# A change to a kernel

A Trainium2 kernel in Tile for eight cores. Each change is traced through the code before it is run; then its result is given, and at the end why.

## The inputs

From the reference program:

~~~python
kernel_name = 'mk_conv_seq_d2_conv_nchw128_bf2295'
~~~

The reference program's inputs, by name, type and shape, before any split over the cores:

~~~text
x: bfloat16 [4, 128, 64, 64]
L0_conv_Wq: bfloat16 [128, 128]
L0_conv_bq: bfloat16 [128]
L0_conv_Wk: bfloat16 [128, 128]
L0_conv_bk: bfloat16 [128]
L0_conv_Wv: bfloat16 [128, 128]
L0_conv_bv: bfloat16 [128]
L0_conv_Wo: bfloat16 [128, 128]
L0_conv_bo: bfloat16 [128]
L0_conv_gamma: bfloat16 [128]
L0_conv_beta: bfloat16 [128]
L1_conv_conv_spatial_w: bfloat16 [128, 128, 3, 3]
L1_conv_conv_spatial_b: bfloat16 [128]
L1_conv_conv_spectral_w: bfloat16 [256, 256, 1, 1]
L1_conv_conv_spectral_b: bfloat16 [256]
L1_conv_in_proj_w: bfloat16 [512, 128]
L1_conv_conv1d_w: bfloat16 [256, 1, 4]
L1_conv_conv1d_b: bfloat16 [256]
L1_conv_x_proj_w: bfloat16 [40, 256]
L1_conv_dt_proj_w: bfloat16 [256, 8]
L1_conv_dt_proj_b: bfloat16 [256]
L1_conv_A_log: bfloat16 [256, 16]
L1_conv_D: bfloat16 [256]
L1_conv_out_proj_w: bfloat16 [128, 256]
~~~

## The kernel

This version passes the check below.

~~~python
import numpy as np
import ml_dtypes
import concourse.bass as bass
import concourse.tile as tile
from concourse import mybir
F32 = mybir.dt.float32
BF16 = mybir.dt.bfloat16
AF = mybir.ActivationFunctionType
OP = mybir.AluOpType
GROUPS = [list(range(8))]
NTOK = 4096
LENS = [256, 512, 512, 512, 512, 512, 512, 256, 256, 256]
STARTS = [sum(LENS[:i]) for i in range(len(LENS))]
NCH = len(LENS)
TM = max(LENS)
HM = TM // 2
NQ = NTOK // 2
THR = 60.0
RG = 4
SENT = .2
DVE_DRIVE = (0,)
E = mybir.EngineType
ORDERED = {E.PE, E.Activation, E.DVE, E.Pool}
NH = 4
NKB = NTOK // 128
SCALE = 32 ** -0.5
def input_shard_spec():
    return {"x": (("core_a", "core_b"), None, None, None)}
def _constants():
    hk = np.zeros(64)
    for w in range(1, 64, 2):
        hk[w] = 1.0 / np.tan(np.pi * w / 64) / 32
    i = np.arange(64)
    hm = hk[(i[None, :] - i[:, None]) % 64]
    hr = hk[(i[None, :] + i[:, None]) % 64]
    rr = ((i[None, :] + i[:, None]) % 64 == 0).astype(np.float64)
    z = np.zeros((64, 64))
    same = np.block([[hm, z], [z, hm]])
    mir_h = np.block([[z, hr], [hr, z]])
    mir_r = np.block([[z, rr], [rr, z]])
    ident = np.eye(128)
    ones0 = np.zeros((128, 128))
    ones0[0] = 1.0
    delta = np.zeros((128, 128))
    delta[0, 0] = 1.0
    delta[1, :64] = -hk
    heads = np.kron(np.eye(4), np.ones((32, 32)))
    ones = np.ones((128, 128))
    cst = np.stack([ident, same, mir_h, mir_r, ones0, delta, heads, ones], axis=1)
    return cst.astype(ml_dtypes.bfloat16)
def kernel(tc, ins, outs):
    nc = tc.nc
    out = outs[0]
    pid = nc.partition_id()
    half = pid % 2
    pair = pid // 2
    nc.scalar.preload_act_table_set("natural_log_exp_and_others")
    cst_dram = nc.inline_tensor(_constants(), name="csts")
    ones512_dram = nc.inline_tensor(
        np.concatenate([np.ones((1, 512)), np.zeros((127, 512))]).astype(ml_dtypes.bfloat16), name="ones512")
    from contextlib import ExitStack
    with ExitStack() as es:
        cpool = es.enter_context(tc.sbuf_pool(name="consts", bufs=1))
        dpool = es.enter_context(tc.tile_pool(name="dram", bufs=2, space=bass.MemoryType.DRAM))
        wpool = es.enter_context(tc.sbuf_pool(name="work", bufs=2))
        spool_cm = tc.sbuf_pool(name="setup", bufs=1)
        spool = spool_cm.__enter__()
        ps_s = es.enter_context(tc.psum_pool(name="ps_s", bufs=2))
        ps_pv = es.enter_context(tc.psum_pool(name="ps_pv", bufs=1))
        ps_y = es.enter_context(tc.psum_pool(name="ps_y", bufs=1))
        ps_o = es.enter_context(tc.psum_pool(name="ps_o", bufs=2))
        def const(shape, dt, name):
            return cpool.tile(shape, dt, name=name, tag=name)
        def psum(name, dt=F32, n=512):
            return ps_o.tile([128, n], dt, name=name, tag="o")
        x_flat = ins["x"][0].rearrange("c h w -> c (h w)")
        wqkvo = const([128, 4, 128], BF16, "wqkvo")
        bqk = const([128, 2], BF16, "bqk")
        bqf = const([128, 2], F32, "bqf")
        for i, nm in enumerate("qk"):
            nc.scalar.dma_start(out=wqkvo[:, i, :], in_=ins[f"L0_conv_W{nm}"][:, :])
            nc.scalar.dma_start(out=bqk[:, i:i + 1], in_=ins[f"L0_conv_b{nm}"].rearrange("(p o) -> p o", o=1))
        nc.scalar.dma_start(out=wqkvo[:, 2, :], in_=ins["L0_conv_Wv"][:, :])
        nc.vector.tensor_copy(bqf[:], bqk[:])
        xb = spool.tile([128, NTOK], BF16, name="xb", tag="xb", bufs=1)
        for i in range(4):
            nc.sync.dma_start(out=xb[:, i * 1024:(i + 1) * 1024], in_=x_flat[:, i * 1024:(i + 1) * 1024])
        xq = const([128, NQ], BF16, "xq")
        for st_, ln in zip(STARTS, LENS):
            nc.gpsimd.dma_start(out=xq[:, st_ // 2:(st_ + ln) // 2], in_=x_flat[:, bass.ds(half * (ln // 2) + st_, ln // 2)])
        nc.sync.dma_start(out=wqkvo[:, 3, :], in_=ins["L0_conv_Wo"][:, :])
        csts = const([128, 8, 128], BF16, "cst_sb")
        nc.sync.dma_start(out=csts[:], in_=cst_dram[:])
        ident, m_same, m_mirh, m_mirr, ones0, delta, m_heads, m_ones = (csts[:, i, :] for i in range(8))
        ones512 = const([128, 512], BF16, "ones512_sb")
        nc.sync.dma_start(out=ones512[:], in_=ones512_dram[:])
        vecs = const([128, 16], BF16, "vecs")
        vecf = const([128, 16], F32, "vecf")
        nc.gpsimd.memset(vecs[:], 0.0)
        col = lambda ap: ap.rearrange("(p o) -> p o", o=1)
        VQ, VK, VV, VG, VB, VSB, VBR, VBI, VDT, VD, VCO, VCX = range(12)
        for i, nm in ((VV, "L0_conv_bv"), (VG, "L0_conv_gamma"), (VB, "L0_conv_beta"), (VSB, "L1_conv_conv_spatial_b")):
            nc.sync.dma_start(out=vecs[:, i:i + 1], in_=col(ins[nm][:]))
        dyn = lambda ap, h: ap[bass.ds(h * 128, 128)]
        other = 1 - half
        nc.sync.dma_start(out=vecs[:, VDT:VDT + 1], in_=col(dyn(ins["L1_conv_dt_proj_b"], half)))
        nc.sync.dma_start(out=vecs[:, VD:VD + 1], in_=col(dyn(ins["L1_conv_D"], half)))
        nc.vector.tensor_copy(vecf[:], vecs[:])
        kt = const([128, NTOK], BF16, "kt")
        v = const([128, NKB, NH, 33], BF16, "v")
        qt = const([128, NQ], BF16, "qt")
        qmb = [const([128, NH, HM], BF16, f"qm{k}") for k in range(2)]
        qm = lambda k: qmb[k % 2][:, :, 0:LENS[k] // 2]
        nc.vector.memset(qmb[0][:], 0.0)
        nc.vector.memset(v[:, :, :, 32:33], 1.0)
        nc.gpsimd.memset(qmb[1][:], 0.0)
        def qproj(a, b):
            pq = psum("pq")
            nc.tensor.matmul(pq[:, 0:b - a], lhsT=wqkvo[:, 0, :], rhs=xq[:, a:b], start=True, stop=True)
            nc.vector.tensor_scalar(out=qt[:, a:b], in0=pq[:, 0:b - a], scalar1=bqf[:, 0:1], scalar2=None, op0=OP.add)
        def qmask(k, eng):
            a, b = STARTS[k] // 2, (STARTS[k] + LENS[k]) // 2
            for h in range(NH):
                eng.tensor_copy(qm(k)[32 * h:32 * h + 32, h, :], qt[32 * h:32 * h + 32, a:b])
        qproj(0, LENS[0] // 2)
        qmask(0, nc.vector)
        for i in range(8):
            pk = psum("pk")
            nc.tensor.matmul(pk[:], lhsT=wqkvo[:, 1, :], rhs=xb[:, i * 512:(i + 1) * 512], start=True, stop=True)
            nc.vector.tensor_scalar(out=kt[:, i * 512:(i + 1) * 512], in0=pk[:], scalar1=bqf[:, 1:2], scalar2=None, op0=OP.add)
            pv_ = psum("pvp")
            for b in range(4):
                nc.tensor.matmul(pv_[:, b * 128:(b + 1) * 128], lhsT=xb[:, (4 * i + b) * 128:(4 * i + b + 1) * 128], rhs=wqkvo[:, 2, :], start=True, stop=True)
            nc.scalar.copy(v[:, 4 * i:4 * i + 4, :, 0:32], pv_[:].rearrange("p (b h d) -> p b h d", b=4, h=NH))
        def later_queries():
            edges = [LENS[0] // 2]
            while edges[-1] < NQ:
                edges.append(min(edges[-1] + 512, NQ))
            for a, b in zip(edges[:-1], edges[1:]):
                qproj(a, b)
            qmask(1, nc.gpsimd)
        flag_i = const([128, 1], mybir.dt.int32, "flag_i")
        flag_m = const([128, HM], mybir.dt.uint16, "flag_m")
        oslow = const([128, NQ // 128, 128], BF16, "oslow")
        nc.gpsimd.memset(oslow[:], 0.0)
        def bound():
            q2 = spool.tile([128, NQ], BF16, name="q2", tag="q2", bufs=1)
            nc.vector.tensor_tensor(q2[:], qt[:], qt[:], OP.mult)
            qx = spool.tile([128, 8], F32, name="qx", tag="qx", bufs=1)
            for i in range(NQ // 512):
                pn = psum("pn")
                nc.tensor.matmul(pn[:], lhsT=m_heads, rhs=q2[:, i * 512:(i + 1) * 512], start=True, stop=True)
                nc.vector.reduce_max(qx[:, i:i + 1], pn[:], axis=mybir.AxisListType.X)
            nc.vector.reduce_max(qx[:, 4:5], qx[:, 0:4], axis=mybir.AxisListType.X)
            kx = spool.tile([128, 128], F32, name="kx", tag="kx", bufs=1)
            for i in range(4):
                nc.vector.tensor_reduce(kx[:, 8 + i:9 + i], kt[:, i * 1024:(i + 1) * 1024], axis=mybir.AxisListType.X, op=OP.max, apply_absolute_value=True)
            nc.vector.reduce_max(kx[:, 0:1], kx[:, 8:12], axis=mybir.AxisListType.X)
            k2 = spool.tile([128, 128], BF16, name="k2", tag="k2", bufs=1)
            nc.gpsimd.memset(k2[:], 0.0)
            nc.vector.tensor_tensor(k2[:, 0:1], kx[:, 0:1], kx[:, 0:1], OP.mult)
            pn = psum("pn2", n=128)
            nc.tensor.matmul(pn[:], lhsT=m_heads, rhs=k2[:], start=True, stop=True)
            nc.vector.tensor_scalar(out=kx[:, 1:2], in0=pn[:, 0:1], scalar1=1e15, scalar2=None, op0=OP.min)
            nc.vector.tensor_scalar(out=qx[:, 5:6], in0=qx[:, 4:5], scalar1=1e15, scalar2=kx[:, 1:2], op0=OP.min, op1=OP.mult)
            nc.vector.tensor_scalar(out=k2[:], in0=ident, scalar1=qx[:, 5:6], scalar2=None, op0=OP.mult)
            pm = psum("pm", n=128)
            nc.tensor.matmul(pm[:], lhsT=m_ones, rhs=k2[:], start=True, stop=True)
            nc.vector.reduce_max(kx[:, 2:3], pm[:], axis=mybir.AxisListType.X)
            nc.vector.tensor_scalar(out=flag_i[:], in0=kx[:, 2:3], scalar1=(THR / SCALE) ** 2, scalar2=None, op0=OP.is_gt)
            nc.vector.tensor_scalar(out=flag_m[:], in0=kx[:, 2:3].broadcast_to([128, HM]), scalar1=(THR / SCALE) ** 2, scalar2=None, op0=OP.is_gt)
        def guarded():
            E = mybir.EngineType
            fv = nc.values_load(flag_i[0:1, 0:1], engines=[E.PE, E.Activation, E.DVE], min_val=0, max_val=1)
            with tc.If(fv > 0):
                for k in range(NCH):
                    for qb in range(LENS[k] // 256):
                        blk = STARTS[k] // 256 + qb
                        for h in range(NH):
                            q_ = wpool.tile([128, 128], BF16, name="q_", tag="q_")
                            nc.vector.memset(q_[:], 0.0)
                            nc.vector.tensor_copy(q_[32 * h:32 * h + 32, :], qt[32 * h:32 * h + 32, blk * 128:(blk + 1) * 128])
                            mx = wpool.tile([128, 10], F32, name="mx", tag="mx")
                            for j in range(8):
                                sp = psum("sp")
                                nc.tensor.matmul(sp[:], lhsT=q_[:], rhs=kt[:, j * 512:(j + 1) * 512], start=True, stop=True)
                                nc.vector.reduce_max(mx[:, j:j + 1], sp[:], axis=mybir.AxisListType.X)
                            nc.vector.reduce_max(mx[:, 8:9], mx[:, 0:8], axis=mybir.AxisListType.X)
                            nc.vector.tensor_scalar(out=mx[:, 9:10], in0=mx[:, 8:9], scalar1=-SCALE, scalar2=None, op0=OP.mult)
                            acc = wpool.tile([128, 34], F32, name="acc", tag="acc")
                            nc.vector.memset(acc[:], 0.0)
                            for j in range(8):
                                sp = psum("sp")
                                nc.tensor.matmul(sp[:], lhsT=q_[:], rhs=kt[:, j * 512:(j + 1) * 512], start=True, stop=True)
                                pe_ = wpool.tile([128, 1024], BF16, name="pe_", tag="p", bufs=5)
                                nc.scalar.activation(pe_[:, 0:512], sp[:], AF.Exp, bias=mx[:, 9:10], scale=SCALE)
                                tp = ps_o.tile([128, 4, 128], BF16, name="tp", tag="o")
                                for c in range(4):
                                    nc.tensor.transpose(tp[:, c, :], pe_[:, c * 128:(c + 1) * 128], ident)
                                nc.vector.tensor_copy(pe_[:, 512:1024], tp[:].rearrange("p c k -> p (c k)"))
                                pa = psum("pa", n=64)
                                for c in range(4):
                                    nc.tensor.matmul(pa[:, 0:33], lhsT=pe_[:, 512 + c * 128:512 + (c + 1) * 128], rhs=v[:, 4 * j + c, h, :], start=(c == 0), stop=(c == 3))
                                nc.vector.tensor_tensor(acc[:, 0:33], acc[:, 0:33], pa[:, 0:33], OP.add)
                            nc.vector.reciprocal(acc[:, 33:34], acc[:, 32:33])
                            nc.vector.tensor_scalar(out=oslow[:, blk, 32 * h:32 * h + 32], in0=acc[:, 0:32], scalar1=acc[:, 33:34], scalar2=None, op0=OP.mult)
        later_queries()
        bound()
        def tr(dst, srcs):
            pt = ps_o.tile([128, len(srcs), 128], BF16, name="ptr", tag="o")
            for i, s in enumerate(srcs):
                p_in, f_in = s.shape
                nc.tensor.transpose(pt[0:f_in, i, 0:p_in], s, ident[0:p_in, 0:p_in])
            nc.vector.tensor_copy(dst, pt[0:dst.shape[0], :, 0:dst.shape[2]])
        stg = lambda shape, dt, name: spool.tile(shape, dt, name=name, tag=name, bufs=1)
        crow = const([128, 128], BF16, "crow")
        nc.gpsimd.memset(crow[:], 0.0)
        bor = stg([1, 128], BF16, "bor")
        nc.sync.dma_start(out=bor[:], in_=ins["L0_conv_bo"].rearrange("(o d) -> o d", o=1))
        bvm = stg([128, 128], BF16, "bvm")
        nc.gpsimd.memset(bvm[:], 0.0)
        nc.vector.tensor_copy(bvm[:, 0:1], vecs[:, VV:VV + 1])
        pc = psum("pc", n=128)
        nc.tensor.matmul(pc[:], lhsT=bvm[:], rhs=wqkvo[:, 3, :], start=True, stop=True)
        nc.vector.tensor_tensor(crow[0:1, :], pc[0:1, :], bor[:], OP.add)
        x1 = const([128, 3 + NTOK], BF16, "x1")
        nc.gpsimd.memset(x1[:, 0:3], 0.0)
        yg = const([128, NTOK], BF16, "yg")
        zt = const([128, 32, 3, 128], BF16, "zt")
        state = const([128, 16], F32, "state")
        nc.gpsimd.memset(state[:], 0.0)
        eps = const([128, 1], F32, "eps")
        nc.gpsimd.memset(eps[:], 1e-5)
        steps = []
        pvs, probs = {}, {}
        for k in range(NCH):
            nk = 2 * HM // LENS[k]
            steps += [(k, kb, nk) for kb in range(0, NKB, nk)]
        sc = {}
        def score(g):
            if g >= len(steps):
                return
            k, kb, nk = steps[g]
            hl = LENS[k] // 2
            t = ps_s.tile([128, nk, NH, hl], F32, name="s", tag="s")
            if nk == 1:
                for hh in range(2):
                    nc.tensor.matmul(t[:, 0, 2 * hh:2 * hh + 2, :], lhsT=kt[:, kb * 128:(kb + 1) * 128],
                                     rhs=qm(k)[:, 2 * hh:2 * hh + 2, :], start=True, stop=True)
            else:
                for j in range(nk):
                    nc.tensor.matmul(t[:, j], lhsT=kt[:, (kb + j) * 128:(kb + j + 1) * 128], rhs=qm(k), start=True, stop=True)
            sc[g] = t
        def expo(g):
            k, kb, nk = steps[g]
            p = wpool.tile([128, nk, NH, LENS[k] // 2], BF16, name="p", tag="p", bufs=5)
            nc.scalar.activation(p[:], sc.pop(g)[:], AF.Exp, scale=SCALE)
            probs[g] = p
        def values(g):
            k, kb, nk = steps[g]
            nb = LENS[k] // 256
            if kb == 0:
                pvs[k] = ps_pv.tile([128, nb, NH, 33], F32, name="pv", tag="pv", padded_shape=[128, 2, NH, 33])
            pv, p = pvs[k], probs.pop(g)
            for j in range(nk):
                for qb in range(nb):
                    for h in range(NH):
                        nc.tensor.matmul(pv[:, qb, h, :], lhsT=p[:, j, h, qb * 128:(qb + 1) * 128], rhs=v[:, kb + j, h, :],
                                         start=(kb + j + qb + h == 0), stop=(kb + j == NKB - 1), skip_group_check=True)
        pend = []
        def step(g, i, n):
            expo(g)
            score(g + 2)
            pend.append(g)
            take = 0 if i < 2 else 1 if i < 4 else 2
            if i == n - 1:
                take = len(pend)
            for _ in range(min(take, len(pend))):
                values(pend.pop(0))
        def finish(k, at):
            hl = LENS[k] // 2
            nb = hl // 128
            q0 = STARTS[k] // 2
            wt = lambda shape, dt, name: wpool.tile(shape, dt, name=name, tag=f"{name}{nb}")
            c = {}
            def f0():
                pv = pvs.pop(k)
                rec = wt([128, nb, NH, 1], F32, "rec")
                nc.vector.reciprocal(rec[:], pv[:, :, :, 32:33])
                c["on"] = on = wt([128, nb, NH, 32], BF16, "on")
                nc.vector.tensor_tensor(on[:], pv[:, :, :, 0:32], rec[:].broadcast_to([128, nb, NH, 32]), OP.mult)
                nc.vector.copy_predicated(on[:].rearrange("p b h d -> p (b h d)"), flag_m[:, 0:hl],
                                          oslow[:, q0 // 128:q0 // 128 + nb, :].rearrange("p b c -> p (b c)"))
            def f1():
                c["pt"] = pt = ps_o.tile([128, nb, 128], BF16, name="ptr", tag="o")
                for qb in range(nb):
                    nc.tensor.transpose(pt[:, qb, :], c["on"][:, qb].rearrange("p h d -> p (h d)"), ident)
            def f2():
                c["ot"] = ot = wt([128, nb, 128], BF16, "ot")
                nc.vector.tensor_copy(ot[:], c["pt"][:])
            def f3():
                c["yp"] = yp = psum("yp", n=hl)
                for qb in range(nb):
                    sl = yp[:, qb * 128:(qb + 1) * 128]
                    nc.tensor.matmul(sl, lhsT=c["ot"][:, qb, :], rhs=wqkvo[:, 3, :], start=True, stop=False)
                    nc.tensor.matmul(sl, lhsT=xq[:, q0 + qb * 128:q0 + (qb + 1) * 128], rhs=ident, start=False, stop=False)
                    nc.tensor.matmul(sl, lhsT=ones0, rhs=crow[:], start=False, stop=True)
            def f4():
                st = wt([128, nb, 6], F32, "st")
                c["mv"] = mv = wt([128, nb, 2], F32, "mv")
                for qb in range(nb):
                    nc.vector.bn_stats(st[:, qb, :], c["yp"][:, qb * 128:(qb + 1) * 128])
                for qb in range(nb):
                    nc.vector.bn_aggr(mv[:, qb, :], st[:, qb, :])
            def f5():
                c["rs"] = rs = wt([128, nb, 1], F32, "rs")
                nc.scalar.activation(rs[:], c["mv"][:, :, 1:2], AF.Ln, bias=eps[:])
                nc.scalar.activation(rs[:], rs[:], AF.Exp, scale=-0.5)
            def f6():
                c["xn"] = xn = wt([128, nb, 128], BF16, "xn")
                for qb in range(nb):
                    nc.vector.tensor_scalar(out=xn[:, qb, :], in0=c["yp"][:, qb * 128:(qb + 1) * 128], scalar1=c["mv"][:, qb, 0:1],
                                            scalar2=c["rs"][:, qb, :], op0=OP.subtract, op1=OP.mult)
            def f7():
                c["xt"] = xt = ps_o.tile([128, hl], BF16, name="xt", tag="o")
                for qb in range(nb):
                    nc.tensor.transpose(xt[:, qb * 128:(qb + 1) * 128], c["xn"][:, qb, :], ident)
            def f8():
                c["xo"] = xo = wt([128, hl], BF16, "xo")
                nc.vector.tensor_scalar(out=xo[:], in0=c["xt"][:], scalar1=vecf[:, VG:VG + 1], scalar2=vecf[:, VB:VB + 1], op0=OP.mult, op1=OP.add)
            def f9():
                c["xe"] = xe = wpool.tile([128, 8 * HM], BF16, name="xe", tag="xe", bufs=1)[:, 0:8 * hl].rearrange("p (r f) -> p r f", r=8)
                with tc.collective(replica_groups=GROUPS, shared_outs=[xe], sems=1, stream="x") as cc:
                    (recv,) = cc.sems
                    inc = cc.remote_dma_broadcast_einops(xe, c["xo"][:], remote_sem=recv, repeat="R p f -> S p R f")
                    cc.wait_inc(recv, inc, acquire=[xe])
            def f10():
                t0 = 3 + STARTS[k]
                nc.gpsimd.tensor_copy(x1[:, t0:t0 + 2 * hl], c["xe"].rearrange("p (b j) f -> p b (j f)", j=2)[:, bass.ds(pair, 1), :].squeeze(1))
            for pos, fn in ((.0, f0), (.03, f1), (.05, f2), (.065, f3), (.09, f4), (.145, f5), (.165, f6), (.18, f7), (.20, f8), (.205, f9), (.305, f10)):
                at(pos, fn)
        done = []
        score(0)
        score(1)
        n0 = sum(1 for t in steps if t[0] == 0)
        for g in range(n0):
            step(g, g, n0)
        guarded()
        cw = stg([128, 128 * 9], BF16, "cw")
        nc.sync.dma_start(out=cw[:], in_=ins["L1_conv_conv_spatial_w"].rearrange("o c a b -> o (c a b)"))
        sw = stg([128, 2, 2, 128], BF16, "sw")
        for i in range(2):
            nc.sync.dma_start(out=sw[:, i].rearrange("p a b -> p (a b)"),
                              in_=ins["L1_conv_conv_spectral_w"][i * 128:(i + 1) * 128].rearrange("o c a b -> o (c a b)"))
        ipw = stg([128, 3, 128], BF16, "ipw")
        nc.sync.dma_start(out=ipw[:, 0, :], in_=dyn(ins["L1_conv_in_proj_w"], half))
        nc.sync.dma_start(out=ipw[:, 1, :], in_=dyn(ins["L1_conv_in_proj_w"], other))
        nc.sync.dma_start(out=ipw[:, 2, :], in_=ins["L1_conv_in_proj_w"][bass.ds(half * 128 + 256, 128)])
        c1w = stg([128, 2, 4], BF16, "c1w")
        c1f = stg([128, 2, 4], F32, "c1f")
        cbr = stg([1, 2, 128], BF16, "cbr")
        xpw = stg([40, 2, 128], BF16, "xpw")
        opw = stg([128, 128], BF16, "opw")
        for i, h in enumerate((half, other)):
            nc.sync.dma_start(out=c1w[:, i, :], in_=dyn(ins["L1_conv_conv1d_w"], h).rearrange("d o k -> d (o k)"))
            nc.sync.dma_start(out=cbr[:, i, :], in_=dyn(ins["L1_conv_conv1d_b"], h).rearrange("(o d) -> o d", o=1))
            nc.sync.dma_start(out=xpw[:, i, :], in_=ins["L1_conv_x_proj_w"][:, bass.ds(h * 128, 128)])
        nc.sync.dma_start(out=opw[:], in_=ins["L1_conv_out_proj_w"][:, bass.ds(half * 128, 128)])
        dpw = stg([128, 8], BF16, "dpw")
        nc.sync.dma_start(out=dpw[:], in_=dyn(ins["L1_conv_dt_proj_w"], half))
        alog = stg([128, 16], BF16, "alog")
        nc.sync.dma_start(out=alog[:], in_=dyn(ins["L1_conv_A_log"], half))
        nc.vector.tensor_copy(c1f[:], c1w[:])
        aneg = const([128, 16], F32, "aneg")
        nc.scalar.activation(aneg[:], alog[:], AF.Exp)
        nc.vector.tensor_scalar(out=aneg[:], in0=aneg[:], scalar1=-1.0, scalar2=None, op0=OP.mult)
        comb = stg([128, 4, 128], BF16, "comb")
        w11, w12, w21, w22 = sw[:, 0, 0, :], sw[:, 0, 1, :], sw[:, 1, 0, :], sw[:, 1, 1, :]
        for i, (a, b, op) in enumerate(((w12, w21, OP.subtract), (w12, w21, OP.add), (w11, w22, OP.subtract), (w11, w22, OP.add))):
            nc.vector.tensor_tensor(comb[:, i, :], a, b, op)
        nc.vector.tensor_scalar(out=comb[:, 0, :], in0=comb[:, 0, :], scalar1=0.25, scalar2=None, op0=OP.mult)
        nc.vector.tensor_scalar(out=comb[:, 1, :], in0=comb[:, 1, :], scalar1=-0.25, scalar2=None, op0=OP.mult)
        nc.vector.tensor_scalar(out=comb[:, 2:4, :], in0=comb[:, 2:4, :], scalar1=0.25, scalar2=None, op0=OP.mult)
        cwt = stg([128, 9, 128], BF16, "cwt")
        nc.vector.tensor_scalar(out=cwt[:], in0=cw[:].rearrange("p (c t) -> p t c", t=9), scalar1=0.5, scalar2=None, op0=OP.mult)
        nc.vector.tensor_tensor(cwt[:, 4, :], cwt[:, 4, :], comb[:, 3, :], OP.add)
        convw = const([128, 9, 128], BF16, "convw")
        tr(convw[:, 0:4, :], [cwt[:, i, :] for i in range(4)])
        tr(convw[:, 4:8, :], [cwt[:, i, :] for i in range(4, 8)])
        tr(convw[:, 8:9, :], [cwt[:, 8, :]])
        zw = const([128, 3, 128], BF16, "zw")
        tr(zw[:], [comb[:, i, :] for i in range(3)])
        ipk = stg([128, 2, 4, 128], BF16, "ipk")
        for i in range(2):
            for k in range(4):
                nc.vector.tensor_scalar(out=ipk[:, i, k, :], in0=ipw[:, i, :], scalar1=c1f[:, i, k:k + 1], scalar2=None, op0=OP.mult)
        xcw = const([128, 2, 4, 128], BF16, "xcw")
        for i in range(2):
            tr(xcw[:, i], [ipk[:, i, k, :] for k in range(4)])
        zpw = const([128, 1, 128], BF16, "zpw")
        tr(zpw[:], [ipw[:, 2, :]])
        opt = const([128, 1, 128], BF16, "opt")
        tr(opt[:], [opw[:]])
        xpt = const([128, 2, 128], BF16, "xpt")
        nc.gpsimd.memset(xpt[:], 0.0)
        tr(xpt[:, :, 0:40], [xpw[:, 0, :], xpw[:, 1, :]])
        dpt = const([128, 1, 128], BF16, "dpt")
        nc.gpsimd.memset(dpt[:], 0.0)
        tr(dpt[0:8], [dpw[:]])
        cbrow = const([128, 2, 128], BF16, "cbrow")
        nc.gpsimd.memset(cbrow[:], 0.0)
        nc.vector.tensor_copy(cbrow[0:1], cbr[:])
        diagd = const([128, 128], BF16, "diagd")
        nc.vector.tensor_scalar(out=diagd[:], in0=ident, scalar1=vecf[:, VD:VD + 1], scalar2=None, op0=OP.mult)
        hsb = const([128, 1], F32, "hsb")
        nc.vector.tensor_scalar(out=hsb[:], in0=vecf[:, VSB:VSB + 1], scalar1=0.5, scalar2=None, op0=OP.mult)
        sbrow = const([128, 128], BF16, "sbrow")
        nc.gpsimd.memset(sbrow[:], 0.0)
        for i in range(2):
            nc.sync.dma_start(out=sbrow[i:i + 1, :], in_=ins["L1_conv_conv_spectral_b"][i * 128:(i + 1) * 128].rearrange("(o d) -> o d", o=1))
        nc.vector.tensor_scalar(out=sbrow[0:2, :], in0=sbrow[0:2, :], scalar1=0.5, scalar2=None, op0=OP.mult)
        spool_cm.__exit__(None, None, None)
        mpool = es.enter_context(tc.sbuf_pool(name="mamba", bufs=2, reuse_waits="tile"))
        keep = {}
        def prepare(k, at):
            T = LENS[k]
            base = 3 + STARTS[k]
            mt = lambda shape, dt, name, bufs=1: mpool.tile(shape, dt, name=name, tag=name, bufs=bufs, padded_shape=shape[:-1] + [TM])
            c = keep[k] = {}
            def conv(i, part):
                if part == 0:
                    c["px"] = psum("px", n=T)
                px = c["px"]
                if i == 2:
                    nc.tensor.matmul(px[:], lhsT=zpw[:, 0, :], rhs=x1[:, base:base + T], start=True, stop=True)
                elif part < 4:
                    nc.tensor.matmul(px[:], lhsT=xcw[:, i, part, :], rhs=x1[:, base - 3 + part:base - 3 + part + T], start=(part == 0), stop=False)
                else:
                    nc.tensor.matmul(px[:], lhsT=cbrow[:, i, :], rhs=ones512[:, 0:T], start=False, stop=True)
            def clamp(i):
                if i == 0:
                    c["xm"] = mt([128, 3, T], BF16, "xm")
                nc.vector.tensor_scalar(out=c["xm"][:, i, :], in0=c["px"][:], scalar1=-40.0, scalar2=None, op0=OP.max)
            def silu(i):
                if i == 0:
                    c["sg"] = mt([128, 3, T], F32, "sg")
                    nc.scalar.activation(c["sg"][:], c["xm"][:], AF.Exp, scale=-1.0)
                elif i == 1:
                    nc.scalar.activation(c["sg"][:], c["sg"][:], AF.Ln, bias=1.0)
                else:
                    c["xs"] = mt([128, 3, T], BF16, "xs", 2)
                    nc.scalar.activation(c["xs"][:], c["sg"][:], AF.Exp, scale=-1.0)
            def gate():
                nc.vector.tensor_tensor(c["xs"][:], c["xm"][:], c["xs"][:], OP.mult)
            def xproj():
                c["pd"] = pd = psum("pd", n=T)
                for i in range(2):
                    nc.tensor.matmul(pd[:], lhsT=xpt[:, i, :], rhs=c["xs"][:, i, :], start=(i == 0), stop=(i == 1))
            def xdcopy():
                c["xd"] = xd = mt([128, T], BF16, "xd")
                nc.vector.tensor_copy(xd[:], c["pd"][:])
                c["scr"] = scr = dpool.tile([32, T], BF16, name="scr", tag=f"scr{T}")
                nc.sync.dma_start(out=scr[:], in_=xd[8:40, :])
            def dtproj():
                c["pt"] = psum("pt", n=T)
                nc.tensor.matmul(c["pt"][:], lhsT=dpt[:, 0, :], rhs=c["xd"][:], start=True, stop=True)
            def dtmin():
                c["dtm"] = dtm = mt([128, T], F32, "dtm")
                nc.vector.tensor_scalar(out=dtm[:], in0=c["pt"][:], scalar1=vecf[:, VDT:VDT + 1], scalar2=40.0, op0=OP.add, op1=OP.min)
            def softplus():
                nc.scalar.activation(c["dtm"][:], c["dtm"][:], AF.Exp)
                nc.scalar.activation(c["dtm"][:], c["dtm"][:], AF.Ln, bias=1.0)
            def dtmax():
                c["dt"] = dt = mt([128, T], F32, "dt", 2)
                nc.vector.scalar_tensor_tensor(out=dt[:], in0=c["pt"][:], scalar=vecf[:, VDT:VDT + 1], in1=c["dtm"][:], op0=OP.add, op1=OP.max)
                c["dtx"] = dtx = mt([128, T], BF16, "dtx", 2)
                nc.vector.tensor_tensor(dtx[:], dt[:], c["xs"][:, 0, :], OP.mult)
            def zmul(t_):
                c["pz"] = pz = psum("pz", n=384)
                nc.tensor.matmul(pz[:], lhsT=x1[:, 3 + 128 * t_:3 + 128 * (t_ + 1)], rhs=zw[:].rearrange("p a b -> p (a b)"), start=True, stop=True)
            def zcopy(t_):
                (nc.scalar.copy if k >= NCH - 4 else nc.vector.tensor_copy)(zt[:, t_].rearrange("p a b -> p (a b)"), c["pz"][:])
            for i, p0, pe in ((0, .32, .415), (1, .425, .52), (2, .53, .55)):
                n = 5 if i < 2 else 1
                for part in range(n):
                    at(p0 + (pe - .025 - p0) * part / n, lambda i=i, part=part: conv(i, part))
                at(pe, lambda i=i: clamp(i))
            for i in range(3):
                at(.575 + .03 * i, lambda i=i: silu(i))
            for pos, fn in ((.685, gate), (.70, xproj), (.735, xdcopy), (.745, dtproj), (.775, dtmin), (.80, softplus), (.85, dtmax)):
                at(pos, fn)
            at(.86, lambda: decay_in(k, 0))
            at(.76, lambda: spread(k, 0))
            at(.82, lambda: spread(k, 1))
            at(.975, lambda: drive(k, 0))
            tl = range(STARTS[k] // 128, (STARTS[k] + T) // 128)
            for j, t_ in enumerate(tl):
                at(.86 + .11 * j / len(tl), lambda t_=t_: zmul(t_))
                at(.86 + .11 * (j + .9) / len(tl), lambda t_=t_: zcopy(t_))
        def spread(k, g):
            T = LENS[k]
            c = keep[k]
            for w in range(2):
                t_ = mpool.tile([128, 4, T], BF16, name=f"bc{w}", tag=f"bc{w}", bufs=3, padded_shape=[128, 4, TM])
                nc.sync.dma_start(out=t_[:], in_=c["scr"][w * 16 + 4 * g:w * 16 + 4 * g + 4, :].partition_broadcast(128))
                c["bc", w, g] = t_
        def decay_in(k, g):
            T = LENS[k]
            c = keep[k]
            c["da", g] = da = mpool.tile([128, 4, T], F32, name="da", tag="da", bufs=2, padded_shape=[128, 4, TM])
            for n in range(4):
                nc.gpsimd.tensor_scalar(out=da[:, n, :], in0=c["dt"][:], scalar1=aneg[:, 4 * g + n:4 * g + n + 1], scalar2=1.0, op0=OP.mult, op1=OP.mult)
        def drive(k, g):
            T = LENS[k]
            c = keep[k]
            c["db", g] = db = mpool.tile([128, 4, T], BF16, name="db", tag="db", bufs=2, padded_shape=[128, 4, TM])
            eng = nc.vector if g in DVE_DRIVE or (k == NCH - 1 and g == 2) else nc.gpsimd
            eng.tensor_tensor(db[:], c["dtx"][:].unsqueeze(1).broadcast_to([128, 4, T]), c["bc", 0, g][:], OP.mult)
        def scan(k, at):
            T = LENS[k]
            c = keep[k]
            mt = lambda shape, dt, name, bufs=1: mpool.tile(shape, dt, name=name, tag=name, bufs=bufs, padded_shape=shape[:-1] + [TM])
            def first():
                c["py"] = py = ps_y.tile([128, T], F32, name="py", tag="py")
                nc.tensor.matmul(py[:], lhsT=diagd[:], rhs=c["xs"][:, 0, :], start=True, stop=False)
            def decay(g):
                nc.scalar.activation(c["da", g][:], c["da", g][:], AF.Exp)
            def scan1(g, n):
                if n == 0:
                    c["h", g] = mt([128, 4, T], BF16, "h", 2)
                nc.vector.tensor_tensor_scan(c["h", g][:, n, :], c["da", g][:, n, :], c["db", g][:, n, :], state[:, 4 * g + n:4 * g + n + 1], OP.mult, OP.add)
            def emit(g):
                h = c["h", g]
                c["hc", g] = hc = mt([128, 4, T], BF16, "hc", 2)
                nc.vector.tensor_tensor(hc[:], h[:], c["bc", 1, g][:], OP.mult)
                nc.vector.tensor_copy(state[:, 4 * g:4 * g + 4], h[:, :, T - 1])
            def summ(g, n):
                nc.tensor.matmul(c["py"][:], lhsT=ident, rhs=c["hc", g][:, n, :], start=False, stop=(g == 3 and n == 3))
            def gated():
                nc.vector.tensor_tensor(yg[:, STARTS[k]:STARTS[k] + T], c["py"][:], c["xs"][:, 2, :], OP.mult)
                del keep[k]
            at(.232, first)
            for g in range(4):
                b = .25 * g
                at(b + .005, lambda g=g: decay(g))
                for n in range(4):
                    at(b + .045 + .04 * n, lambda g=g, n=n: scan1(g, n))
                at(b + .20, lambda g=g: emit(g))
                for n in range(4):
                    at(b + .235 + .055 * n, lambda g=g, n=n: summ(g, n))
                if g < 3:
                    at(b + .03, lambda g=g: decay_in(k, g + 1))
                    at(b + .12, lambda g=g: drive(k, g + 1))
                if g < 2:
                    at(b + .02, lambda g=g: spread(k, g + 2))
            at(1.225, gated)
        def output(r0, r1, at, p0, p1, busy):
            n = (r1 - r0) * 64
            c = {}
            mm = []
            def add(o, lhsT, rhs):
                mm.append((o, lhsT, rhs))
            row = lambda r: (r - r0) * 64
            for dy in (-1, 0, 1):
                lo, hi = max(r0, -dy), min(r1, 64 - dy)
                if hi <= lo:
                    continue
                for dx in (-1, 0, 1):
                    wgt = convw[:, (dy + 1) * 3 + dx + 1, :]
                    src = x1[:, 3 + (lo + dy) * 64:3 + (hi + dy) * 64]
                    dst = (row(lo), row(hi), None)
                    if dx:
                        a, b = (1, 64) if dx < 0 else (0, 63)
                        src = src.rearrange("p (r w) -> p r w", w=64)[:, :, a + dx:b + dx]
                        dst = (row(lo), row(hi), (a, b))
                    add(dst, wgt, src)
            for t_ in range(32):
                a, b = max(2 * t_, r0), min(2 * t_ + 2, r1)
                if a < b:
                    add((row(a), row(b), None), zt[:, t_, 0, :], m_same[:, (a - 2 * t_) * 64:(b - 2 * t_) * 64])
                pieces = [(0, 0, 64, 128), (63, 63, 0, 64)] if t_ == 0 else [(63 - 2 * t_, 64 - 2 * t_, 0, 128)]
                for ra, rb, ca, cb in pieces:
                    lo, hi = max(ra, r0), min(rb + 1, r1)
                    if lo < hi:
                        cols = slice(ca + (lo - ra) * 64, ca + (hi - ra) * 64)
                        add((row(lo), row(hi), None), zt[:, t_, 1, :], m_mirh[:, cols])
                        add((row(lo), row(hi), None), zt[:, t_, 2, :], m_mirr[:, cols])
            if r0 == 0:
                add((0, 64, None), sbrow[:], delta[:, 0:64])
            add((0, n, None), opt[:, 0, :], yg[:, r0 * 64:r1 * 64])
            def mul(i):
                if i == 0:
                    c["po"] = psum("po", n=n)
                (a, b, w), l, r = mm[i]
                dst = c["po"][:, a:b]
                if w:
                    dst = dst.rearrange("p (r w) -> p r w", w=64)[:, :, w[0]:w[1]]
                nc.tensor.matmul(dst, lhsT=l, rhs=r, start=(i == 0), stop=(i == len(mm) - 1), skip_group_check=True)
            def evac():
                c["og"] = og = mpool.tile([128, n], BF16, name="og", tag="og", padded_shape=[128, 256])
                if busy:
                    nc.scalar.activation(og[:], c["po"][:], AF.Identity, bias=hsb[:])
                else:
                    nc.vector.tensor_scalar(out=og[:], in0=c["po"][:], scalar1=hsb[:], scalar2=None, op0=OP.add)
            def send():
                c["oe"] = oe = mpool.tile([128, 8 * 256], BF16, name="oe", tag="oe", bufs=2)[:, 0:8 * n].rearrange("p (r f) -> p r f", r=8)
                with tc.collective(replica_groups=GROUPS, shared_outs=[oe], sems=1, stream="o") as cc:
                    (recv,) = cc.sems
                    inc = cc.remote_dma_broadcast_einops(oe, c["og"][:], remote_sem=recv, repeat="R p f -> S p R f")
                    cc.wait_inc(recv, inc, acquire=[oe])
            def store():
                os_ = mpool.tile([128, 4, n], BF16, name="os_", tag="os_", bufs=1, padded_shape=[128, 4, 256])
                pr = c["oe"].rearrange("p (b j) f -> p b j f", j=2)
                (nc.gpsimd if busy else nc.vector).tensor_tensor(os_[:], pr[:, :, 0, :], pr[:, :, 1, :], OP.add)
                nc.sync.dma_start(out=out.rearrange("b c h w -> c b (h w)")[:, :, r0 * 64:r1 * 64], in_=os_[:])
            w = (p1 - p0)
            for i in range(len(mm)):
                at(p0 + .7 * w * i / len(mm), lambda i=i: mul(i))
            at(p0 + .92 * w, evac)
            at(p0 + w, send)
            at(p0 + w + SENT, store)
        def row_groups(k):
            r1 = (STARTS[k] + LENS[k]) // 64
            r0 = STARTS[k] // 64
            last = r1 == 64
            hi = (max(r0 - 1, 65 - r1), 64 if last else r1 - 1)
            lo = (65 - r1 if not last else 0, min(65 - r0, hi[0]))
            split = lambda a, b: [(i, min(i + RG, b)) for i in range(a, b, RG)] if b > a else []
            return split(*lo), split(*hi)
        g0 = n0
        with tc.manual_schedule(engines=ORDERED):
            late = []
            for k in range(1, NCH + 3):
                ev = [(p, fn) for p, fn in late]
                late = []
                count = [0]
                def at(pos, fn):
                    count[0] += 1
                    (ev if pos < 1.0 else late).append((pos if pos < 1.0 else pos - 1.0, fn))
                if k < NCH:
                    n = sum(1 for t in steps if t[0] == k)
                    for i in range(n):
                        at((i + .5) / n, lambda g=g0 + i, i=i, n=n: step(g, i, n))
                    g0 += n
                    if k + 1 < NCH:
                        at(.35, lambda k=k: qmask(k + 1, nc.gpsimd))
                if k - 1 < NCH:
                    push = .1 if k == 1 else 0.
                    shifted = lambda pos, fn: at(min(pos + push, max(pos, 1.03)), fn)
                    finish(k - 1, shifted)
                    prepare(k - 1, shifted)
                if 0 <= k - 2 < NCH:
                    scan(k - 2, at)
                jobs = []
                if 0 <= k - 2 < NCH:
                    jobs += row_groups(k - 2)[0]
                if 0 <= k - 3 < NCH:
                    jobs += row_groups(k - 3)[1]
                done += jobs
                for j, (r0, r1) in enumerate(jobs):
                    lo_, hi_ = (.24, 1.0) if k <= NCH else (.02, .9)
                    w = (hi_ - lo_) / len(jobs)
                    output(r0, r1, at, lo_ + w * j, lo_ + w * (j + .98), NCH - 3 <= k <= NCH + 1)
                for _, fn in sorted(ev, key=lambda e: e[0]):
                    fn()
            for _, fn in sorted(late, key=lambda e: e[0]):
                fn()
        assert sorted(r for a, b in done for r in range(a, b)) == list(range(64)), done
~~~

## The check

Each version is built for the chip and then run in the instruction-level simulator with its race detector on. The run must end, and the outputs must be finite and agree with the reference within bounds. A version can fail by a data race, a semaphore race, a deadlock, NaN or inf, wrong values, a read of memory that it has not written, or a refusal by the build. The simulator fills memory that was never written with NaN and refuses most reads of bytes that still belong to an earlier tile. Tile gives a tile its slot at its first write; tiles of one tag take their slots in the order in which the code first writes them, while other ready work may be reordered; a deadlock over slots is found when the kernel is built.

## Change 1, to the kernel above

~~~diff
--- before.py
+++ after.py
@@ -9,7 +9,7 @@
 OP = mybir.AluOpType
 GROUPS = [list(range(8))]
 NTOK = 4096
-LENS = [256, 512, 512, 512, 512, 512, 512, 256, 256, 256]
+LENS = [512] * 8
 STARTS = [sum(LENS[:i]) for i in range(len(LENS))]
 NCH = len(LENS)
 TM = max(LENS)
@@ -479,7 +479,7 @@
                 c["pz"] = pz = psum("pz", n=384)
                 nc.tensor.matmul(pz[:], lhsT=x1[:, 3 + 128 * t_:3 + 128 * (t_ + 1)], rhs=zw[:].rearrange("p a b -> p (a b)"), start=True, stop=True)
             def zcopy(t_):
-                (nc.scalar.copy if k >= NCH - 4 else nc.vector.tensor_copy)(zt[:, t_].rearrange("p a b -> p (a b)"), c["pz"][:])
+                (nc.scalar.copy if k == NCH - 1 else nc.vector.tensor_copy)(zt[:, t_].rearrange("p a b -> p (a b)"), c["pz"][:])
             for i, p0, pe in ((0, .32, .415), (1, .425, .52), (2, .53, .55)):
                 n = 5 if i < 2 else 1
                 for part in range(n):
@@ -514,7 +514,7 @@
             T = LENS[k]
             c = keep[k]
             c["db", g] = db = mpool.tile([128, 4, T], BF16, name="db", tag="db", bufs=2, padded_shape=[128, 4, TM])
-            eng = nc.vector if g in DVE_DRIVE or (k == NCH - 1 and g == 2) else nc.gpsimd
+            eng = nc.vector if g in DVE_DRIVE else nc.gpsimd
             eng.tensor_tensor(db[:], c["dtx"][:].unsqueeze(1).broadcast_to([128, 4, T]), c["bc", 0, g][:], OP.mult)
         def scan(k, at):
             T = LENS[k]
@@ -660,7 +660,7 @@
                 for j, (r0, r1) in enumerate(jobs):
                     lo_, hi_ = (.24, 1.0) if k <= NCH else (.02, .9)
                     w = (hi_ - lo_) / len(jobs)
-                    output(r0, r1, at, lo_ + w * j, lo_ + w * (j + .98), NCH - 3 <= k <= NCH + 1)
+                    output(r0, r1, at, lo_ + w * j, lo_ + w * (j + .98), NCH <= k <= NCH + 1)
                 for _, fn in sorted(ev, key=lambda e: e[0]):
                     fn()
             for _, fn in sorted(late, key=lambda e: e[0]):
~~~

### Trace

1. The diff, in order.
   - `LENS` becomes eight chunks of 512. `STARTS`, `NCH` = 8, `steps`, `row_groups` and every per-chunk shape follow; `TM` = 512 and `HM` = 256 stay.
   - `zcopy` uses ScalarE only for k = 7. It reads PSUM tag "o" and writes `zt`.
   - `drive` drops the special case for the last chunk, so g = 2 there runs on GpSimd, writing tag "db".
   - `busy` now holds for k = 8 and 9. It picks the engine of `evac` and of `store`.

2. Do shapes and space still fit? A score tile is 1·4·256·4 = 4096 bytes, two banks, and two buffers take 4 banks. `ps_pv` (1056 bytes) takes 1, `ps_y` 1 and `ps_o` 2, so 8 in all. Each score matmul covers 2·256 = 512 columns, one bank. The work tags ending in 1 vanish, so SBUF only shrinks.

3. Are the queries for chunk 0 written in time? `qproj(0, 256)` writes `qt[:, 0:256]`, then `qmask(0)` fills 256 columns of `qmb[0]`. `later_queries` has edges 256, 768, 1280, 1792, 2048, each piece at most 512. `qmask(1)` follows it, before the first loop body. `qmask(2)` rewrites `qmb[0]` at .35 of k = 1, after every chunk 0 score. Closed.

4. Do the changed engines have legal operands? ScalarE and VectorE both read PSUM, as the Trainium skill's PSUM page states, and `zt` is SBUF. `drive` on GpSimd reads `dtx` and `bc`, both SBUF; `store` likewise touches only SBUF tiles. Closed.

5. Does the `push` of k = 1 scramble chunk 0, which now has four z tiles? `zmul` 2 lands at 1.015; `zcopy` 2, `zmul` 3 and `zcopy` 3 all clip to 1.03. The sort is stable and they were appended in that order. `drive(0,0)` also lands at .03 of k = 2, before `scan1` at .045. Order holds, and only one "pz" is open at once.

6. Is every output row made once? With r0 = 8k, chunks 0 to 3 give empty ranges (k = 3: hi (33,31), lo (33,33)). k = 4: lo 25–30, hi 31–38. k = 5: 17–24 and 39–46. k = 6: 9–16 and 47–54. k = 7: 0–8 and 55–63. All 64 rows appear once, so the assert passes.

7. Is `yg` written before `opt` reads it? `at(1.225, gated)` puts `gated` for chunk j at .225 of iteration j + 3.
   - k = 6: lo of chunk 4 needs row 30, chunk 3, whose `gated` is at .225; jobs start at .24. Holds.
   - k = 9: jobs are rows 0–3, 4–7, 8, 47–50, 51–54, with w = .88/5 = .176. The first hi job starts at .548, after `gated(6)` at .225. Holds.
   - k = 10: hi of chunk 7, rows 55–63, splits by `RG` into 55–58, 59–62 and 63, so `len(jobs)` = 3 and w = .2933. This needs exact positions.

8. First job of k = 10: p0 = .02, p1 = .02 + .2933·.98 = .3075, inner width .2875. Matmuls: 9 convolution, 3 `m_same` (tiles 27, 28, 29), 4 mirror (tiles 3 and 4, two each), 1 `opt`, total 17. The last sits at .02 + .7·.2875·16/17 = .209, before `gated(7)` at .225. With the old lengths the final hi was rows 59–63, two jobs, w = .44, and `opt` fell near .304, behind `gated`.

9. What does that `opt` read? `add((0, n, None), opt[:, 0, :], yg[:, r0 * 64:r1 * 64])` takes `yg` columns 3520 to 3775. Rows 56–58, columns 3584 upward, belong to chunk 7, and only `gated(7)` writes them. The matmul is traced before that write, so Tile sees a read followed by a write and makes the write wait. No earlier line fills those columns: `yg` has no memset. The tile already owns its slot from chunk 0, so this is no stale tile; the bytes hold the simulator's NaN. The matmul adds NaN into "po", `evac` carries it to `og`, and `store` to the output. The second job starts at .313, after `gated`.

10. Weighing: PSUM slots, row coverage, queries and engine choices close. The early `opt` read is fixed by trace order and certain on every schedule. Finite results in rows 56–58 are not possible; the forecast is NaN, with a report of an unwritten read as the nearest other form.

Verdict before the run: it produces NaN or inf (chance of passing: 3 in 100).

### Result

The version read memory that it had not written, or went out of bounds.

~~~text
concourse.bass_interp.WorkerFailure: Worker process crashed during simulation: 1 (exit code 1), 2 (exit code 1), 3 (exit code 1), 4 (exit code 1), 5 (exit code 1), 6 (exit code 1), 7 (exit code 1), 8 (exit code 1)
Worker 1 raised RuntimeError: Attempt to read data for sbuf tensor yg_317 (id: 31) accessed memory that's partially uninitialized
(The other workers' errors are in this exception's `raised`, and on stderr.)
~~~

## Trying a fix

Steps 7 to 9 found this fault: the message's partly uninitialized `yg_317` is `yg`, read by the `opt` matmul at .209 of k = 10, before `gated(7)` at .225. That iteration's `opt` reads must be traced after `gated(7)`; k = 9 already orders its reads.

~~~diff
--- before.py
+++ after.py
@@ -659,5 +659,5 @@
                 done += jobs
                 for j, (r0, r1) in enumerate(jobs):
-                    lo_, hi_ = (.24, 1.0) if k <= NCH else (.02, .9)
+                    lo_, hi_ = (.02, .9) if k == NCH + 1 else (.24, 1.0)
                     w = (hi_ - lo_) / len(jobs)
                     output(r0, r1, at, lo_ + w * j, lo_ + w * (j + .98), NCH <= k <= NCH + 1)
~~~

At k = 10 every output matmul now sits at .24 or later, behind `gated(7)` at .225, so rows 55 to 63 read written `yg`. The three jobs send at .488, .742 and .995; stores fall at .688, .942 and 1.195, the last in the final `late` loop, so two `oe` buffers suffice. "po" stays single. Other iterations keep their positions. The remaining risk is a second fault hidden by the crash. Chance of passing: 90 in 100.

The patched version passed the check.

The pass confirms that starting the jobs of k = 10 at .24 removes the unwritten read and that the check finds no second fault behind it; the patched version was not run on a chip. The patch cures the fault. It gives up the start at .02, so convolution matmuls that never needed `gated(7)` are also traced after it. By the code, `gated(7)` could move instead: its last `summ` is at 1.15. That place was not tried.

## Why change 1 failed

A tile's read must be traced after the write that fills its bytes, because Tile keeps the traced order of a read and a write of the same bytes and does not turn an early read into a wait. Here the traced order comes from fractional positions, and the number of jobs sets those of the reads. Before the change the final rows 59–63 made two jobs, which put the first `opt` at .304, behind `gated`. By the code a chip would be harmed: rows 56–58 would be built from leftover bytes (not run).

The trace in hindsight. The trace reached the true cause, but the outcome it named was not the one that came. Step 8 decided it. Its positions and its 17 matmuls recount correctly, as do the row ranges of step 6 and the columns of step 9.

Step 9 is false in "The matmul adds NaN into "po"": the simulator refused the read of `yg`, so no NaN went on. Step 10 repeats this in "the forecast is NaN", although it put an unwritten read as the nearest other form. Since the refusal came in the simulation, the build had accepted the slots and space of step 2. The pass of the patched version, which differs from the failing one in one line, bears out steps 3 to 6 and the reading of k = 9 in step 7.

To carry over. When chunk lengths change in a schedule ordered by fractional positions, recompute for every iteration, the last ones included, where each read falls against the write that fills its bytes, also one carried over from the iteration before, because the number of jobs and of matmuls in each job sets the positions of the reads.
